# A change to a kernel

A Trainium2 kernel in raw Bass. Each change is traced through the code before it is run; then its result is given, and at the end why.

## The inputs

From the reference program:

~~~python
kernel_name = 'mk_gnn_preln_d4_gnn_r8_22ed6f'
~~~

The reference program's inputs, by name, type and shape:

~~~text
x: float32 [6250, 64]
src: int32 [200000]
dst: int32 [200000]
edge_attr_16: float32 [200000, 16]
edge_attr_8: float32 [200000, 8]
edge_weight: float32 [200000]
L0_gnn_W: float32 [3, 64, 64]
L0_gnn_b: float32 [3, 64]
L1_gnn_W1: float32 [64, 80]
L1_gnn_W2: float32 [64, 64]
L1_gnn_att_l: float32 [64]
L1_gnn_att_r: float32 [64]
L1_gnn_bias: float32 [64]
L1_gnn_ln_gamma: float32 [64]
L1_gnn_ln_beta: float32 [64]
L2_gnn_W1: float32 [136, 64]
L2_gnn_b1: float32 [64]
L2_gnn_W2: float32 [64, 64]
L2_gnn_b2: float32 [64]
L3_gnn_W: float32 [64, 64]
L3_gnn_attn_l: float32 [64]
L3_gnn_attn_r: float32 [64]
L3_gnn_bias: float32 [64]
~~~

## The kernel

This version passes the check below. Parts that the changes do not touch are left out, as marked.

~~~python
import math
from contextlib import ExitStack
import numpy as np
import concourse.bass as bass
from concourse import mybir
F32 = mybir.dt.float32
I32 = mybir.dt.int32
BF16 = mybir.dt.bfloat16
ALU = mybir.AluOpType
ACT = mybir.ActivationFunctionType
AX = mybir.AxisListType
P = 128
N_NODES = 6250
N_EDGES = 200000
D = 64
LAYERS = 3
D16, D8 = 16, 8
T = -(-N_NODES // P)
TP = -(-T // 4) * 4
# ... lines 20 to 25 stand in the diff
CA = 4
BODY_A = 8
NGR = KC // 2
NCH = NGR // BODY
# ... lines 30 to 34 left out
SCHED = 7
SCHED_A = 4
PAY = 32
NO_DST = 8192
W_AT, SRC_AT, DST_AT, E16_AT, E8_AT = 0, 1, 2, 3, 19
ROW = D + 1
NGA = KC // CA
# ... lines 42 to 45 left out
RING = 4
COLS = RING * 2 * BODY
ITER = NG // BODY
# ... lines 49 to 59 stand in the diff
NO_SCORE = -2.0 ** 60
BIG = 2.0 ** 100
START = 2.0 ** 90
# ... lines 63 to 66 left out
assert STEPS_N % 2 == 1 and KC % (2 * BODY) == 0 and NCH % RING == 1
assert NCH * BODY_A == NGA and (NCH - PEELED_A) % RING_A == 0 and NA - NGA <= RING_A * BODY_A - 2 * BODY_A
assert P * SCHED_A >= NA + BODY_A and NGA < 512 and ITER_A == NCH + 6
assert NG - NGR <= RING * BODY - BODY and NG - NGR >= T - 1
assert max(PLACED) * 2 * SLAB <= 512 and sum(PLACED) * 2 * SLAB == KC and KC % (2 * SLAB) == 0
assert NS * P >= N_EDGES and P * SCHED >= NG + BODY and NCH == ITER - 3
C_ID, C_TRI, C_IOTA, C_ONE, C_BIN, C_GRP = 0, P, 2 * P, 3 * P, 4 * P, 4 * P + NB
# ... lines 74 to 76 left out
C_ROW = C_MID + NB
# ... lines 78 to 81 left out
def need(eng, sem, value):
    if isinstance(value, int) and value <= 0:
        return
    eng.wait_ge(sem, value)
class Own:
    def __init__(self, eng, sem):
        self.eng, self.sem, self.n = eng, sem, 0
    def wait(self, back=0):
        need(self.eng, self.sem, self.n - back)
# ... lines 91 to 93 left out
def build(nc, d, out):
    with ExitStack() as ctx:
        def sb(name, shape, dt=F32):
            return ctx.enter_context(nc.sbuf_tensor(name, shape, dt))
        def sem(name):
            return ctx.enter_context(nc.semaphore(name))
        X = sb("X", [P, TP, D])
        MASK_END = CA * NA
        EB_END = MASK_END + BODY * 2 * D8
        G_START = max(EB_END, 7 * KC - COLS * ROW)
        UZ_START = G_START + COLS * ROW
# ... lines 105 to 111 left out
        G = area[:, G_START:UZ_START].rearrange("p (s c) -> p s c", c=ROW)
# ... lines 113 to 123 left out
        SRC = sb("SRC", [P, KC + 2 * BODY], I32)
# ... lines 125 to 127 left out
        bucket, mask, signs, rank, dst_raw, pos, pos_hi = (area[:, i * KC:(i + 1) * KC] for i in range(7))
# ... lines 129 to 137 left out
        slab = y_flat[:, 0:2 * SLAB * PAY].rearrange("p (h s c) -> p h s c", h=2, c=PAY)
        slab_pos = sb("slab_pos", [P, 2, SLAB], I32)
# ... lines 140 to 155 left out
        quads = sb("quads", [1, P * SCHED // 4], I32)
        const = sb("const", [P, C_ALL])
        ident, tri = const[:, C_ID:C_ID + P], const[:, C_TRI:C_TRI + P]
# ... lines 159 to 163 left out
        own_row = const[:, C_ROW:C_ROW + 1]
# ... lines 165 to 191 left out
        OHB = sb("OHB", [P, 8, 2, P], BF16)
        OH_A = OH[:, :, :, :].rearrange("p q s c -> p (q s c)").rearrange("p (q s c) -> p q s c", q=4, s=CA)
        OHB_A = OHB[:, :, :, :].rearrange("p q s c -> p (q s c)").rearrange("p (q s c) -> p q s c", q=4, s=CA)
        EL = sb("EL", [P, 8, CA])
# ... lines 196 to 222 left out
        chosen = sb("chosen", [P, ON_CHIP])
        code = OHB[:, :, :, :].rearrange("p q s c -> p (q s c)")[:, 0:ON_CHIP * P]
# ... lines 225 to 228 left out
        chosen_e = chosen[:, 0:ON_CHIP_E]
# ... lines 230 to 241 left out
        def tile_hot(t):
            at = t % SLOTS // 2 * (ON_CHIP * P)
            return tile_rows[t % 2][:, at:at + ON_CHIP * P]
# ... lines 245 to 247 left out
        bank = [ctx.enter_context(nc.psum_tensor(f"bank{i}", [P, 512], F32)) for i in range(8)]
        ps_x = [bank[0], bank[1]]
        ps_m = [bank[2], bank[7]]
        ps_e = [bank[3], bank[4]]
# ... lines 252 to 258 stand in the diff
        e8_items = nc.dram_tensor("e8_items", (P, NG * 2 * D8), F32).ap()
        packed_rows = packed.rearrange("p s c -> (p s) c")
        packed_groups = packed.rearrange("p (g s) c -> p g s c", s=2)
# ... lines 262 to 268 left out
        cleared, quads_made = sem("cleared"), sem("quads_made")
        e8_out = [sem("e8_out0"), sem("e8_out1")]
        e8_in, group_in, src_made, rows_here = sem("e8_in"), sem("group_in"), sem("src_made"), sem("rows_here")
        dve_done = sem("dve_done")
        counted, prefixes = sem("counted"), sem("prefixes")
        bucket_made, signs_summed = sem("bucket_made"), sem("signs_summed")
# ... lines 275 to 281 stand in the diff
        fn_arg, fn_res = sem("fn_arg"), sem("fn_res")
        mm_src, tr_ready = sem("mm_src"), sem("tr_ready")
        blocks_made = sem("blocks_made")
# ... lines 285 to 287 left out
        gathered = [[sem(f"gathered{h}_{q}") for q in range(BODY)] for h in (0, 1, 2)]
# ... lines 289 to 291 left out
        go = sem("go")
# ... lines 293 to 298 left out
        shift_ready, arg_ready, p_ready = sem("shift_ready"), sem("arg_ready"), sem("p_ready")
        zr_ready, agg_ready, acc_done = sem("zr_ready"), sem("agg_ready"), sem("acc_done")
        oht_ready, pre_ready, r_ready = sem("oht_ready"), sem("pre_ready"), sem("r_ready")
# ... lines 302 to 308 stand in the diff
        def n_items(n):
            return NA if PLAN[n][0] == ATT else NG
        ITEMS_BEFORE = [sum(n_items(m) for m in range(n)) for n in range(PASSES)]
        ROWS_BEFORE = [sum(NGA if PLAN[m][0] == ATT else NGR for m in range(n)) for n in range(PASSES + 1)]
        SHARED = {3: 0, 4: NA, 5: NA + NG}
        WINDOWS = {3: 0, 4: 2 * ITER_A + 1, 5: 2 * ITER_A + 1 + ITER}
        def fetched(n):
            return BODY - {GCN: ON_CHIP, MLP: ON_CHIP_E, ATT: 0}[PLAN[n][0]] // 2
# ... lines 317 to 324 stand in the diff
            if on_chip:
                with nc.Fori(1, NCH, engines=[eng.engine], hint_back_edge=True) as i:
                    body(None, i, True)
            with nc.Fori(NCH if on_chip else 1, ITER, engines=[eng.engine], hint_back_edge=True) as i:
# ... lines 329 to 332 left out
        def steps_a(eng, body, lag):
# ... lines 334 to 336 left out
            with nc.Fori(2, ITER_A, engines=[eng.engine], hint_back_edge=True) as i:
# ... lines 338 to 351 left out
        def values(eng, what, n, top):
            loads[0] += 1
            regs = [eng.alloc_register(f"v{loads[0]}_{j}") for j in range(n)]
            eng.load(regs, what)
            return [eng.snap(r, donate=True, min_val=0, max_val=top) for r in regs]
        def items_of(eng, i, back, top):
            return values(eng, sched[0:1, ds(i * BODY + (LAG - back), BODY + back)], BODY + back, top)
# ... lines 359 to 366 stand in the diff
        @block.sync
        def _(sp):
            sp.dma_start(const[:, :], d["constants"]).then_inc(s_const, 16)
            sp.dma_start(dst_raw, d["dst"]).then_inc(s_dst, 16)
# ... lines 371 to 386 left out
            sp.wait_ge(cleared, 1)
            for to, what in small_loads:
                sp.dma_start(to, what).then_inc(s_w, 16)
            sp.dma_start(gid, d["group_ids"]).then_inc(s_gid, 16)
            sp.dma_start(X[:, 0:T, :], d["x"]).then_inc(s_x, 16)
            sp.wait_ge(pos_made, 1)
            for h in range(2):
                sp.dma_start(slab[:, h, :, :], d["payload"][:, h * SLAB:(h + 1) * SLAB, :]).then_inc(slab_in[h], 16)
                sp.dma_start(slab_pos[:, h, :], pos[:, h * SLAB:(h + 1) * SLAB]).then_inc(slab_in[h], 16)
            for j in range(len(PLACED)):
                if j == TABLES_AT:
                    sp.wait_ge(sched_made, 2)
                    sp.dma_start(sched_d.rearrange("(p j) -> p j", p=P), sched_i[:, :]).then_inc(sched_stored, 16)
                    sp.wait_ge(sched_stored, 16)
                    sp.dma_start(sched[0:1, LAG:LAG + P * SCHED], sched_d.rearrange("(a n) -> a n", a=1)).then_inc(sched_loaded, 16)
                    sp.dma_start(sched_ad.rearrange("(p j) -> p j", p=P), sched_ai[:, :]).then_inc(sched_stored, 16)
                    sp.wait_ge(sched_stored, 32)
                    sp.dma_start(sched_a[0:1, LAG:LAG + P * SCHED_A], sched_ad.rearrange("(a n) -> a n", a=1)).then_inc(sched_loaded, 16)
# ... lines 405 to 411 stand in the diff
            for n in range(PASSES):
                sp.wait_ge(table_made, n + 1)
                sp.dma_start(table.rearrange("(p t) c -> p (t c)", p=P),
                             (Y if n else ACC)[:, :, :].rearrange("p t c -> p (t c)")).then_inc(table_stored, 16)
                def indices(i, h):
                    if n == 0:
                        sp.wait_ge(src_made, i + 1)
                    sp.dma_start(idx[:, h, :], SRC[:, ds(i * (2 * BODY) + BODY * h, BODY)]).then_inc(idx_ready[h], 16)
                def rows_of(i, last):
# ... lines 421 to 437 stand in the diff
                        else:
                            sp.wait_ge(taken_e, i + 1)
                        sp.sem_inc(rows_here, 1)
                for h in range(2):
                    indices(0, h)
                with sp.Fori(0, NCH - 1) as i:
                    rows_of(i, False)
                rows_of(NCH - 1, True)
            sp.wait_ge(out_made, 1)
            full = N_NODES // P
            sp.dma_start(out[0:full * P, :].rearrange("(t p) c -> p t c", p=P), X[:, 0:full, :]).then_inc(out_stored, 16)
            sp.dma_start(out[full * P:N_NODES, :], X[0:N_NODES - full * P, full, :]).then_inc(out_stored, 16)
# ... lines 450 to 463 stand in the diff
                pool.wait_ge(table_stored, 16 * (n + 1))
                def gathers(i, slot):
                    for h in range(2):
                        pool.wait_ge(idx_ready[h], i * 16 + 16 * (n * NCH + 1))
                        for q in range(BODY // 2 * h, min(BODY // 2 * (h + 1), fetched(n))):
                            if kind != ATT:
# ... lines 470 to 477 stand in the diff
                                    in_offset=bass.IndirectOffsetOnAxis(ap=idx[:, h, j:j + 1], axis=0),
                                ).then_inc(gathered[LANDS[n]][q], 16)
                if kind == ATT:
                    for c in range(PEELED_A):
                        gathers(c, c % RING_A)
                    with pool.Fori(0, (NCH - PEELED_A) // RING_A) as i:
                        for k in range(RING_A):
                            gathers(i * RING_A + (PEELED_A + k), (PEELED_A + k) % RING_A)
                    continue
                gathers(0, 0)
                with pool.Fori(0, NCH // RING) as i:
                    for k in range(RING):
                        gathers(i * RING + (k + 1), (k + 1) % RING)
        @block.vector
        def _(v):
# ... lines 493 to 503 left out
            def wide(tile):
                return tile[:, :].unsqueeze(2).to_broadcast([P, TP, D])
            def row_of(r):
                return rows[:, r, :].unsqueeze(1).to_broadcast([P, TP, D])
            A, R = small["arg"], small["res"]
            def reduce64(to, what):
                own.wait()
                own.count(v.tensor_reduce(to, what, AX.X, ALU.add))
# ... lines 512 to 530 left out
            own.count(v.memset(X[:, T:TP, :], 0.0))
            own.count(v.memset(sched[:, :], 0))
            own.count(v.memset(sched_a[:, :], 0))
            own.count(v.memset(SRC[:, KC:], 0))
            own.count(v.memset(rank, 0.0))
            own.count(v.tensor_copy(iota_b[:, :], iota))
            own.count(v.tensor_copy(ident_b[:, :], ident))
# ... lines 538 to 544 left out
            with v.Fori(0, low) as b:
# ... lines 546 to 580 left out
            def item_words(ks, cum_of, bits, top, to):
                n_j = ks.shape[-1]
                by_tile = [P, n_j, T]
                before = before_flat[:, 0:n_j * T].rearrange("p (j t) -> p j t", t=T)
                f0, f1 = sched_f[:, 0, 0:n_j], sched_f[:, 1, 0:n_j]
                tt(before, cum_of[:, 0:T].unsqueeze(1).to_broadcast(by_tile), ks.unsqueeze(2).to_broadcast(by_tile), ALU.is_le)
                reduce64(f0, before)
# ... lines 588 to 672 left out
            reduce64(we_low[:, 1:2], ident[:, P - 2 * D8:P])
# ... lines 674 to 694 left out
            tt(HB[:, :, :], rows[:, 0:LAYERS, :], h_["norm"][:, :].unsqueeze(2).to_broadcast([P, LAYERS, D]), ALU.mult)
# ... lines 696 to 716 left out
            def layer_input():
                standardize(U[:, :, :], X[:, :, :])
# ... lines 719 to 722 left out
            def each_step(evict):
# ... lines 724 to 726 left out
                for i in range(STEPS_N):
                    v.wait_ge(y_ready, STEPS_N * m + i + 1)
                    width = {3: D + 2, 4: 2 * D, 5: D, 6: D + 2}[m]
                    got = ps_ty[i % 2][:, 0:4 * width].rearrange("p (t c) -> p t c", t=4)
                    evict(slice(4 * i, 4 * i + 4), got).then_inc(y_copied, 1)
                v.wait_ge(y_copied, STEPS_N * (m + 1))
            def scaled(to, got, at):
                n = to.shape[-1]
                return v.tensor_tensor(to, got, small["a"][:, at].unsqueeze(2).to_broadcast([P, 4, n]), ALU.mult)
# ... lines 736 to 744 left out
            def run_pass(n):
                kind, kb = PLAN[n]
                gb = ITEMS_BEFORE[n]
                eb = SHARED.get(n)
                def weighted_one_hot(g, u, i, q, quad):
                    need(v, agg_ready, g + (gb - 7))
                    need_rows(v, n, quad, u, i)
# ... lines 752 to 755 left out
                def one_hot(g, u, q):
                    need(v, agg_ready, g + (gb - 7))
                    v.tensor_tensor(OHB[:, q, :, :], iota_b[:, :].unsqueeze(1).to_broadcast([P, 2, P]),
                                    DLw[:, 2 * u:2 * u + 2].unsqueeze(2).to_broadcast([P, 2, P]),
# ... lines 760 to 763 left out
                def choose(i, made=None):
                    need(v, code_spread, i + n * (NCH + 1))
                    at = i * (2 * BODY) + (2 * BODY - ON_CHIP)
                    if n == 0:
                        v.wait_ge(src_made, made)
                    move(chosen[:, :], SRC[:, ds(at, ON_CHIP)]).then_inc(chosen_ready, 1)
                def tile_hots(i, u):
# ... lines 771 to 788 stand in the diff
                    need(v, code_spread_e, i)
                    at = i * (2 * BODY) + (2 * BODY - ON_CHIP_E)
                    move(chosen_e, SRC[:, ds(at, ON_CHIP_E)]).then_inc(chosen_ready_e, 1)
                def tile_hots_e(i, u):
                    here = [t_ for t_ in range(u * TILES_A_STEP, min((u + 1) * TILES_A_STEP, T)) if t_ in even_tiles]
# ... lines 794 to 798 left out
                def take_rows_e(i):
                    v.wait_ge(tile_used_e, i * T + T)
                    need(v, h_done, i * (3 * BODY) + 3 * kb)
                    got = ps_rows_e[:, 0:6 * D].rearrange("p (s k c) -> p s c k", s=2, k=3)
                    q = BODY - 1
                    v.tensor_reduce(G[:, on_chip_col(i, q), 0:D], got, AX.X, ALU.add).then_inc(taken_e, 1)
# ... lines 805 to 827 left out
                def add_up(g, r, t):
# ... lines 829 to 831 left out
                    if kind == GCN:
# ... lines 833 to 836 left out
                lag = {GCN: 1, MLP: 7}[kind]
                def step(u, i, t, cols, quad, on_chip):
                    def live(back):
                        return not isinstance(i, int) or 0 <= BODY * i + u - back < NG
# ... lines 841 to 843 left out
                    if kind == MLP:
# ... lines 845 to 857 left out
                        if on_chip:
                            tile_hots_e(i, u)
                        if on_chip and u == 3:
                            choose_e(i + 1)
                        if on_chip and u == 13:
                            take_rows_e(i)
                        return
                    if on_chip:
                        tile_hots(i, u)
                    if live(0):
# ... lines 868 to 874 stand in the diff
                def split_attributes(i):
                    need(v, el_ready, i * BODY + eb)
                    v.wait_ge(e8_in, i * 16 + 16)
# ... lines 878 to 881 left out
                    v.tensor_copy(first, raw.unsqueeze(2).to_broadcast(three)).then_inc(split_done, 1)
# ... lines 883 to 885 left out
                    v.tensor_copy(second, e8_rest[:, :, :].unsqueeze(2).to_broadcast(three)).then_inc(split_done, 1)
                    v.wait_ge(split_done, e0 + 2)
                    v.tensor_tensor(last, e8_rest[:, :, :].unsqueeze(2).to_broadcast([P, BODY, 2, 2 * D8]),
                                    E8P[:, :, 1, :].unsqueeze(2).to_broadcast([P, BODY, 2, 2 * D8]),
                                    ALU.subtract).then_inc(split_done, 1)
                    v.wait_ge(split_done, e0 + 3)
                def windows(i):
                    if kind == GCN:
                        return
                    last = isinstance(i, int) and i == ITER
                    need(v, oh_ready, i * BODY + gb)
                    if not last:
                        if kind == MLP:
# ... lines 899 to 901 left out
                def body(u, i, on_chip):
                    for u in range(BODY) if u is None else [u]:
                        if u == 0:
# ... lines 905 to 907 left out
                            if kind != MLP:
                                body.quad = quads_of(v, i)
                        step(u, i, body.t, body.cols, body.quad, on_chip)
                body.quad = None
                body.made = lambda i: i + 2
                if kind == GCN:
                    choose(0, 1)
                if kind == MLP:
                    choose_e(0)
                clear_sums()
                if n > 0:
                    if n != 1:
                        steps(v, body, lag, on_chip=True)
# ... lines 921 to 927 left out
                    for lo, hi, on_chip in ((1, NCH, True), (NCH, ITER, False)):
                        with nc.Fori(lo, hi, engines=[v.engine], hint_back_edge=True) as i:
                            own.n = (i - lo) * UNPACK_A_OPS[0] + at0
                            unpack_a(i + 3)
                            body(None, i, on_chip)
# ... lines 933 to 946 left out
                with v.Fori(1, NCH - AHEAD) as i:
# ... lines 948 to 951 left out
                at0 = at0 + ops * (NCH - AHEAD - 1)
                body.made = lambda i: NCH
                for lo, hi, on_chip in ((NCH - AHEAD, NCH, True), (NCH, ITER - AHEAD, False)):
                    with v.Fori(lo, hi) as i:
                        own.n = (i - lo) * UNPACK_OPS + at0
                        unpack(i + AHEAD)
                        body(None, i, on_chip)
                    at0 = at0 + UNPACK_OPS * (hi - lo)
                own.n = at0
                with v.Fori(ITER - AHEAD, ITER) as i:
# ... lines 962 to 969 left out
            def att_pass(n):
                kb, gb, eb = PLAN[n][1], ITEMS_BEFORE[n], SHARED[n]
# ... lines 972 to 974 left out
                def own_scores(g, u, r, words):
                    need(v, v_ready, g * 2 + (2 * kb - 14))
                    if u % 4 == 0:
                        v.wait_ge(rows_here, (words[u + 3 + LAG] & 511) + (ROWS_BEFORE[n] + 1))
                    scores = GA_groups[:, bass.ds(words[u + LAG] & 63, 1), :, D].rearrange("p a s -> p (a s)")
                    v.tensor_tensor(EL[:, r, :], scores, own_score[:, ds(g * CA, CA)], ALU.add).then_inc(el_ready, 1)
                def one_hot(g, u, q):
                    need(v, oht_ready, g + (eb - 3))
                    v.tensor_tensor(OHB_A[:, q, :, :], iota_b[:, :].unsqueeze(1).to_broadcast([P, CA, P]),
                                    DLw[:, CA * u:CA * u + CA].unsqueeze(2).to_broadcast([P, CA, P]),
                                    ALU.not_equal).then_inc(oh_ready, 1)
                def largest(g, r):
                    v.wait_ge(x_ready, g + (kb + 1))
                    need(v, dm_done, g + (kb - 7))
                    v.tensor_reduce(sr["gm"][:, r:r + 1], ps_x[r % 2][:, :], AX.X, ALU.max).then_inc(a_done, 1)
# ... lines 990 to 1015 left out
                def exponents(g, r):
                    e0 = g * 3 + 3 * kb
                    v.wait_ge(of_edge, g + (kb + 1))
                    v.tensor_reduce(both[:, r % 2, :, :], ps_e[r % 2][:, 0:6 * CA].rearrange("p (s n k) -> p s n k", n=2, k=3),
                                    AX.X, ALU.add).then_inc(e_done, 1)
# ... lines 1021 to 1032 left out
                def weigh(g, r, slot):
                    v.wait_ge(p_ready, g + (kb + 1))
                    got = GA_groups[:, bass.ds(slot, 1), :, 0:D].rearrange("p a s c -> p (a s) c")
                    v.tensor_tensor(ZR_A[:, r % 2, :, 0:D], got,
                                    ZR_A[:, r % 2, :, D].unsqueeze(2).to_broadcast([P, CA, D]), ALU.mult).then_inc(zr_ready, 1)
# ... lines 1038 to 1044 left out
                def windows(i):
                    last = isinstance(i, int) and i == ITER_A
# ... lines 1047 to 1049 left out
                    need(v, last_made, i * BODY_A + (kb - 2) if not isinstance(i, int) or i > 0 else kb)
                    move(RESw[:, :], RES[:, ds(i * BODY_A, BODY_A + LAG)]).then_inc(win_done, 1)
                    v.wait_ge(win_done, i * 2 + (WINDOWS[n] + (1 if last else 2)))
                def step(u, i, words):
                    def live(back):
                        return not isinstance(i, int) or 0 <= BODY_A * i + u - back < NA
# ... lines 1056 to 1088 left out
                v.wait_ge(rows_here, ROWS_BEFORE[n + 1])
            def three_parts(parts, what, rest):
                own.wait()
                own.count(v.tensor_copy(parts[0], what))
                tt(rest, what, parts[0], ALU.subtract)
                own.wait()
                own.count(v.tensor_copy(parts[1], rest))
# ... lines 1096 to 1102 stand in the diff
            q_, r_, a_, b_, c_, e_, s_ = (nodes(small[k]) for k in ("q", "r", "a", "b", "c", "e", "s"))
            norm_to(r_, U[:, :, :])
            product_starts()
# ... lines 1106 to 1160 left out
            def layer_rows(layer, y):
                hb = HB[:, layer, :].unsqueeze(1).to_broadcast([P, TP, D])
# ... lines 1163 to 1179 left out
            def unpack(j):
                for h in range(2):
# ... lines 1182 to 1186 left out
                    tile_of = TI[:, ds((j * 2 + h) * half, half)].unsqueeze(2).to_broadcast([P, half, 2])
# ... lines 1188 to 1192 left out
            def sources(j):
# ... lines 1194 to 1196 left out
                own.count(v.tensor_scalar(itmp[:, 0, :], words, P - 1, None, ALU.bitwise_and))
# ... lines 1198 to 1202 left out
            def unpack_a(j):
                at_start = own.n
                for h in range(2):
# ... lines 1206 to 1210 left out
                    tile_of = TIA[:, ds((j * 2 + h) * half, half)].unsqueeze(2).to_broadcast([P, half, CA])
# ... lines 1212 to 1337 left out
            v.tensor_tensor(X[:, :, :], X[:, :, :], U[:, :, :], ALU.add).then_inc(out_made, 1)
        @block.scalar
        def _(a):
# ... lines 1341 to 1348 left out
            def node_product(m, n, evict, between, func=ACT.Copy):
# ... lines 1350 to 1353 left out
                def copied(i, b):
                    a.wait_ge(y_ready, STEPS_N * m + i + 1)
                    got = ps_ty[b][:, 0:4 * n].rearrange("p (t c) -> p t c", t=4)
                    evict(slice(4 * i, 4 * i + 4), got).then_inc(y_copied, 1)
# ... lines 1358 to 1364 left out
            def rows_evicted(y, squares):
                def evict(at, got):
                    a.activation(y[:, at, 0:D], got[:, :, 0:D], ACT.Copy)
                    a.activation(dot[:, at], got[:, :, D], ACT.Copy)
                    return a.activation(squares[:, at, 0:D], got[:, :, 0:D], ACT.Square)
# ... lines 1370 to 1377 left out
            def att_pass(n):
                kb, gb, eb = PLAN[n][1], ITEMS_BEFORE[n], SHARED[n]
                sr = small_ring
                def weights(g, r):
# ... lines 1382 to 1387 left out
                    a.activation(sr["dm"][:, r:r + 1], sr["a2"][:, r:r + 1], ACT.Relu, scale=-1.0, bias=last).then_inc(dm_done, 1)
# ... lines 1389 to 1391 left out
                def matrices(g, q, r):
# ... lines 1393 to 1395 left out
                    for c in range(CA):
                        o = a.activation(V_A[:, r % 2, c, :], OHB_A[:, q, c, :], ACT.Identity, scale=-BIG,
                                         bias=EL[:, r, c:c + 1])
# ... lines 1399 to 1401 left out
                    a.activation(OH_A[:, q, :, :], OHB_A[:, q, :, :], ACT.Identity, scale=-1.0, bias=ones[:, 0:1])
                    a.wait_ge(mt_ready, g + (eb + 1))
                    need(a, of_edge, g + (kb - 3))
                    a.activation(OHT_A[:, r % 4, :, :], ps_m[r % 2][:, :].rearrange("p (s c) -> p s c", s=CA),
                                 ACT.Identity, scale=-1.0, bias=ones[:, 0:1]).then_inc(oht_ready, 1)
                def body(u, i):
                    for u in range(BODY_A) if u is None else [u]:
                        if not isinstance(i, int) or 0 <= BODY_A * i + u - 1 < NA:
                            matrices(i * BODY_A + (u - 1), (u - 1) % 4, (u - 1) % 8)
                        if not isinstance(i, int) or 0 <= BODY_A * i + u - 3 < NA:
                            weights(i * BODY_A + (u - 3), (u - 3) % 8)
                steps_a(a, body, 3)
            def mlp_pass(n):
                kb, eb = PLAN[n][1], SHARED[n]
                n_a, n_v = len(odd_tiles), len(even_tiles)
                def codes(i):
# ... lines 1418 to 1420 left out
                    a.activation(code_e, ps_code_e[:, 0:ON_CHIP_E * P], ACT.Identity, bias=own_row).then_inc(code_ready_e, 1)
                def tiles(i, u):
                    here = [t_ for t_ in range(u * TILES_A_STEP, min((u + 1) * TILES_A_STEP, T)) if t_ in odd_tiles]
                    if here and u == 0:
                        a.wait_ge(code_ready_e, i + 1)
                    for tile in here:
                        need(a, tile_used_e, i * T + max(tile - RING_E + 1, 0))
                        a.activation(tile_hot_e(tile), code_e, ACT.Square, scale=-1.0, bias=bins[:, tile:tile + 1]).then_inc(squared_e, 1)
                    for tile in here:
                        a.wait_ge(squared_e, i * n_a + (odd_tiles.index(tile) + 1))
                        a.activation(tile_hot_e(tile), tile_hot_e(tile), ACT.Relu, scale=-1.0, bias=ones[:, 0:1]).then_inc(tile_made_e, 1)
                def transposed(g, r):
                    a.wait_ge(mt_ready, g + (eb + 1))
                    need(a, pre_ready, g + (kb - 7))
                    a.activation(OHT[:, r, :], ps_m[r % 2][:, 0:GE], ACT.Identity)
# ... lines 1436 to 1441 left out
                def body(u, i, on_chip, last=False):
                    if u is None or u == 0:
                        body.quad = quads_of(a, i)
                    for u in range(BODY) if u is None else [u]:
                        if not isinstance(i, int) or 0 <= BODY * i + u - 1 < NG:
                            if u > 0:
                                need_rows(a, n, body.quad, u - 1, i)
# ... lines 1449 to 1451 left out
                        if on_chip:
# ... lines 1453 to 1458 left out
                a.wait_ge(quads_made, 1)
# ... lines 1460 to 1466 left out
                with nc.Fori(1, NCH, engines=[a.engine], hint_back_edge=True) as i:
                    body(None, i, True)
                with nc.Fori(NCH, ITER - 1, engines=[a.engine], hint_back_edge=True) as i:
                    body(None, i, False)
                for u in range(BODY):
                    body(u, ITER - 1, False, last=True)
                body(0, ITER, False, last=True)
# ... lines 1474 to 1481 stand in the diff
                    code_made(n, i)
            def second_pass():
                half = BODY_A // 2
# ... lines 1485 to 1498 left out
                with a.Fori(1, NCH) as i:
                    fetch(i + 4)
                    code_made(1, i + 1)
                for j in range(NCH + 4, ITER_A):
                    fetch(j)
            def first_pass():
# ... lines 1505 to 1516 left out
                        at = ds((j * 2 + h) * (half * 2 * D8), half * 2 * D8)
                        a.dma_start(e8_items[:, at].rearrange("p (s c) -> p s c", c=D8),
                                    pack_buf[h][:, :, E8_AT:E8_AT + D8]).then_inc(e8_out[h], 16)
# ... lines 1520 to 1527 stand in the diff
                for j in range(AHEAD + 1):
                    fetch_groups(j + 1) if j < AHEAD else None
# ... lines 1530 to 1541 left out
                with a.Fori(1, NCH - AHEAD - 1) as i:
                    each(i, True)
                with a.Fori(NCH - AHEAD - 1, NCH) as i:
# ... lines 1545 to 1547 left out
            for j in range(ACT_BINS + 1):
                b = NB - ACT_BINS - 1 + j
                need(a, signs_summed, j - 1)
                a.activation(signs[:, j % 2, :], bucket, ACT.Sign, scale=-1.0, bias=mids[:, b:b + 1],
# ... lines 1552 to 1584 left out
        def _(pe):
# ... lines 1586 to 1591 left out
            pe.matmul(ps_x[1][:, 8:8 + D16], att_l[:, :].to_broadcast([D, P]), W1_1[:, D:D + D16], start=True, stop=True)
            pe.matmul(ps_x[1][:, 32:34], W3T[:, :, :].rearrange("p h c -> p (h c)"), att3[:, :], start=True,
                      stop=True).then_inc(w_small, 1)
            def node_product(m, weight, n, source=U):
                def transposed(i, b):
                    need(pe, ut_ready, STEPS_N * m + i - 1)
                    for k in range(2):
                        pair = source[:, 4 * i + 2 * k:4 * i + 2 * k + 2, :].rearrange("p t c -> p (t c)")
                        o = pe.matmul(ps_tt[b][:, k * P:(k + 1) * P], pair, ident, start=True, stop=True)
# ... lines 1601 to 1618 left out
                o.then_inc(agg_ready, 1)
            def gcn_pass(n):
                def spread(i):
# ... lines 1622 to 1642 stand in the diff
                    if u is None or u == 0:
                        body.cols = Slots(items_of(pe, i, 0, TOP))
                    for u in range(BODY) if u is None else [u]:
                        g = i * BODY + u
                        if on_chip:
                            rows_from_table(i, u)
                        if on_chip and u == 13:
# ... lines 1650 to 1653 left out
                steps(pe, body, 0, on_chip=True)
            def with_tiles(step):
                def body(u, i, on_chip):
                    if u is None:
                        t = Tiles(items_of(pe, i, LAG, TOP), 10)
                        for u in range(BODY):
                            step(u, i, t, on_chip)
                    else:
                        if u == 0:
                            body.t = Tiles(items_of(pe, i, LAG, TOP), 10)
                        step(u, i, body.t, on_chip)
# ... lines 1665 to 1671 left out
            def att_pass(n):
                kb, gb, eb = PLAN[n][1], ITEMS_BEFORE[n], SHARED[n]
# ... lines 1674 to 1679 left out
                def matrix(g, r):
                    need(pe, a_done, g * 3 + (3 * kb - 5))
                    for c in range(CA):
                        if c % 2 == 0:
                            pe.wait_ge(v_ready, g * 2 + (2 * kb + 1 + c // 2))
                        o = pe.transpose(ps_x[r % 2][:, c * P:(c + 1) * P], V_A[:, r % 2, c, :], ident)
# ... lines 1686 to 1699 left out
                def body(u, i):
                    for u in range(BODY_A) if u is None else [u]:
                        def live(back):
                            return not isinstance(i, int) or 0 <= BODY_A * i + u - back < NA
# ... lines 1704 to 1713 left out
            def mlp_pass(n):
                kb, eb = PLAN[n][1], SHARED[n]
# ... lines 1716 to 1737 left out
                def step(u, i, t, on_chip):
                    def live(back):
                        return not isinstance(i, int) or 0 <= BODY * i + u - back < NG
# ... lines 1741 to 1748 left out
                    if on_chip:
                        rows_from_table_e(i, u)
                    if on_chip and u == 6:
# ... lines 1752 to 1840 left out
~~~

## The check

Each version is built for the chip and then run in the instruction-level simulator with its race detector on. The run must end, and the outputs must be finite and agree with the reference within bounds. A version can fail by a data race, a semaphore race, a deadlock, NaN or inf, wrong values, a read of memory that it has not written, or a refusal by the build. The simulator fills memory that was never written with NaN and refuses most reads of bytes that still belong to an earlier tile.

## Change 1, to the kernel above

~~~diff
--- before.py
+++ after.py
@@ -20,6 +20,7 @@
 NB = T + 1
 KC = -(-N_EDGES // (P * 32)) * 32
 SLAB = 16
+LANES = 4
 GE = 2 * P
 BODY = 16
 LAG = 8
@@ -49,11 +50,10 @@
 PASSES = 6
 PIECE = BODY
 AHEAD = 2
-ON_CHIP = 5
+ON_CHIP = 4
 ON_CHIP_E = 2
 RING_E = 7
-SLOTS = 6
-TILES_C = 5
+SLOTS = 8
 TILES_A_STEP = 4
 STEPS_N = TP // 4
 PAD_TILES = TP - T
@@ -252,7 +252,7 @@
         ps_a = [bank[5], bank[6]]
         ps_tt = [bank[5], bank[0]]
         ps_ty = [bank[6], bank[1]]
-        ps_code = [bank[4][:, c * P:(c + 1) * P] for c in range(4)] + [bank[1][:, 0:P]]
+        ps_code = bank[4]
         ps_rows = [bank[2], bank[3], bank[7], bank[0]]
         ps_code_e, ps_rows_e = bank[1], bank[0]
         packed = nc.dram_tensor("packed", (P, NS, PAY), F32).ap()
@@ -275,7 +275,7 @@
         sched_made, sched_stored, sched_loaded = sem("sched_made"), sem("sched_stored"), sem("sched_loaded")
         pos_made = sem("pos_made")
         slab_in = [sem("slab_in0"), sem("slab_in1")]
-        scattered = [sem("scattered0"), sem("scattered1")]
+        scattered = [sem(f"scattered{lane}") for lane in range(LANES)]
         pack_in = [sem("pack_in0"), sem("pack_in1")]
         unpacked = sem("unpacked")
         w_small = sem("w_small")
@@ -302,7 +302,7 @@
         out_made, out_stored = sem("out_made"), sem("out_stored")
         chosen_ready, code_spread, code_ready = sem("chosen_ready"), sem("code_spread"), sem("code_ready")
         tile_ready, tile_used = sem("tile_ready"), sem("tile_used")
-        taken = [sem(f"taken{k}") for k in range(3)]
+        taken = [sem(f"taken{k}") for k in range(ON_CHIP // 2)]
         GCN, ATT, MLP = "gcn", "att", "mlp"
         PLAN = [(GCN, 0), (GCN, NG), (GCN, 2 * NG), (ATT, 0), (MLP, 0), (ATT, NA)]
         SLOPES = {3: 0.01, 5: 0.2}
@@ -317,8 +317,6 @@
         LANDS = [0, 0, 0, 1, 2, 1]
         def landed(n):
             return 32 * NCH * LANDS[:n].count(LANDS[n])
-        def row_place(c):
-            return (2, 0) if c == 0 else ((c - 1) // 2, (c - 1) % 2 * 3 * D)
         def steps(eng, body, lag, on_chip=False):
             for u in range(BODY):
                 body(u, 0, on_chip)
@@ -359,8 +357,8 @@
         def quads_of(eng, i):
             return values(eng, quads[0:1, ds(i * (BODY // 4), BODY // 4 + 1)], BODY // 4 + 1, NGR - 1)
         def need_rows(eng, n, quad, u, i):
-            if u % 4 == 1 or (u == 0 and isinstance(i, int)):
-                eng.wait_ge(rows_here, (quad[(u + 3) // 4] & 1023) + (ROWS_BEFORE[n] + 1))
+            if u % 4 == 2 or (u == 0 and isinstance(i, int)):
+                eng.wait_ge(rows_here, (quad[(u + 2) // 4 if u else 0] & 1023) + (ROWS_BEFORE[n] + 1))
         def ds(start, size):
             return slice(start, start + size) if isinstance(start, int) else bass.ds(start, size)
         block = ctx.enter_context(nc.Block())
@@ -405,7 +403,8 @@
                 sp.wait_ge(pos_made, j + 1)
                 with sp.Fori(max(sum(PLACED[:j]), 1), sum(PLACED[:j + 1])) as i:
                     for h in range(2):
-                        sp.wait_ge(scattered[h], i * (16 * SLAB))
+                        for lane in range(LANES):
+                            sp.wait_ge(scattered[lane], i * (32 * SLAB // LANES) + 16 * SLAB // LANES * (h - 1))
                         at = i * (2 * SLAB) + h * SLAB
                         sp.dma_start(slab[:, h, :, :], d["payload"][:, bass.ds(at, SLAB), :]).then_inc(slab_in[h], 16)
                         sp.dma_start(slab_pos[:, h, :], pos[:, bass.ds(at, SLAB)]).then_inc(slab_in[h], 16)
@@ -421,17 +420,11 @@
                     for h in range(2):
                         end = min(BODY // 2 * (h + 1), fetched(n))
                         for q in range(BODY // 2 * h, end):
-                            if PLAN[n][0] == GCN and q == end - 1 and h == 1:
-                                sp.wait_ge(gathered[LANDS[n]][q], i * 16 + (landed(n) // 2 + 16))
-                                continue
                             sp.wait_ge(gathered[LANDS[n]][q], i * 32 + (landed(n) + 32))
                             if PLAN[n][0] != ATT or q % 2 == 1:
                                 sp.sem_inc(rows_here, 1)
                         if not last:
                             indices(i + 1, h)
-                    if PLAN[n][0] == GCN:
-                        sp.wait_ge(taken[2], i + (n * NCH + 1))
-                        sp.sem_inc(rows_here, 1)
                     for q in range(fetched(n), BODY):
                         if PLAN[n][0] == GCN:
                             sp.wait_ge(taken[q - fetched(n)], i + (n * NCH + 1))
@@ -450,14 +443,20 @@
             sp.wait_ge(out_stored, 32)
         @block.gpsimd
         def _(pool):
-            with pool.Fori(0, KC // (2 * SLAB)) as i:
+            def scatters(i):
                 for h in range(2):
                     pool.wait_ge(slab_in[h], i * 32 + 32)
                     pool.sem_inc(go, 1)
                     for c in range(SLAB):
+                        lane = c % LANES
+                        need(pool, scattered[lane], i * (2 * SLAB // LANES * 16) + (SLAB // LANES * h + c // LANES) * 16)
+                        pool.sem_inc(go, 1)
                         pool.indirect_dma_start(
                             out=packed_rows, out_offset=bass.IndirectOffsetOnAxis(ap=slab_pos[:, h, c:c + 1], axis=0),
-                            in_=slab[:, h, c, :], in_offset=None).then_inc(scattered[h], 16)
+                            in_=slab[:, h, c, :], in_offset=None).then_inc(scattered[c % LANES], 16)
+            scatters(0)
+            with pool.Fori(1, KC // (2 * SLAB)) as i:
+                scatters(i)
             for n, (kind, kb) in enumerate(PLAN):
                 used, before_n, each, late = {GCN: (agg_ready, ITEMS_BEFORE[n], 1, 0), ATT: (zr_ready, kb, 1, 0),
                                               MLP: (h_done, kb, 3, 2)}[kind]
@@ -470,8 +469,13 @@
                                 need(pool, used, i * (BODY * each) + ((before_n + q - BODY + 1) * each - late))
                             elif q % 2 == 0:
                                 need(pool, used, i * BODY_A + (before_n + q // 2 - 2 * BODY_A + 1))
+                            before = q - 2 if q >= 2 else q - 2 + fetched(n)
+                            alone = kind == GCN and ON_CHIP % 2 == 1 and before == fetched(n) - 1
+                            each_chunk = 16 if alone else 32
+                            need(pool, gathered[LANDS[n]][before],
+                                 i * each_chunk + (landed(n) * each_chunk // 32 + (each_chunk if q >= 2 else 0)))
                             pool.sem_inc(go, 1)
-                            for c in range(1 if kind == GCN and q == fetched(n) - 1 else 2):
+                            for c in range(2):
                                 j = 2 * q - BODY * h + c
                                 pool.indirect_dma_start(
                                     out=(GA if kind == ATT else G)[:, slot * 2 * BODY + 2 * q + c, :], out_offset=None, in_=table,
@@ -771,18 +775,16 @@
                     j = i * T + n * NCH * T
                     if u == 0:
                         v.wait_ge(code_ready, i + (n * (NCH + 1) + 1))
-                    for tile in range(u * TILES_C, min((u + 1) * TILES_C, T)):
+                    for tile in range(u * TILES_A_STEP, min((u + 1) * TILES_A_STEP, T)):
                         need(v, tile_used, j + max(tile - SLOTS + 1, 0))
                         v.tensor_scalar(tile_hot(tile), code, float(tile), None, ALU.is_equal).then_inc(tile_ready, 1)
                 def take_rows(i):
                     v.wait_ge(tile_used, i * T + (n * NCH * T + T))
                     need(v, agg_ready, i * BODY + gb)
-                    for k in range(2):
+                    for k in range(ON_CHIP // 2):
+                        q = BODY - ON_CHIP // 2 + k
                         got = ps_rows[k][:, 0:6 * D].rearrange("p (s k c) -> p s c k", s=2, k=3)
-                        v.tensor_reduce(G[:, on_chip_col(i, BODY - 2 + k), 0:D], got, AX.X, ALU.add).then_inc(taken[k], 1)
-                    got = ps_rows[2][:, 0:3 * D].rearrange("p (s k c) -> p s c k", s=1, k=3)
-                    at = ds((i & (RING - 1)) * (2 * BODY) + (2 * BODY - ON_CHIP), 1)
-                    v.tensor_reduce(G[:, at, 0:D], got, AX.X, ALU.add).then_inc(taken[2], 1)
+                        v.tensor_reduce(G[:, on_chip_col(i, q), 0:D], got, AX.X, ALU.add).then_inc(taken[k], 1)
                 def on_chip_col(i, q):
                     return ds((i & (RING - 1)) * (2 * BODY) + 2 * q, 2)
                 def choose_e(i):
@@ -868,7 +870,7 @@
                         weighted_one_hot(g, u, i, u % 8, quad)
                     if on_chip and u == 10:
                         choose(i + 1, body.made(i))
-                    if on_chip and u == 11:
+                    if on_chip and u == 13:
                         take_rows(i)
                     if live(lag):
                         add_up(g - lag, (u - lag) % 8, t[u - lag + LAG])
@@ -1096,7 +1098,7 @@
                 tt(parts[2], rest, parts[1], ALU.subtract)
             v.wait_ge(sched_loaded, 32)
             words_of = sched[0:1, LAG:LAG + P * SCHED].rearrange("a (n f) -> a n f", f=4)
-            v.tensor_scalar(quads[0:1, :], words_of[:, :, 0], 1023, None, ALU.bitwise_and).then_inc(quads_made, 1)
+            v.tensor_scalar(quads[0:1, :], words_of[:, :, 1], 1023, None, ALU.bitwise_and).then_inc(quads_made, 1)
             v.wait_ge(quads_made, 1)
             v.wait_ge(s_x, 16)
             layer_input()
@@ -1474,8 +1476,7 @@
             def code_made(n, i):
                 a.wait_ge(code_spread, i + (n * (NCH + 1) + 1))
                 need(a, tile_ready, i * T + n * NCH * T)
-                a.activation(code[:, 0:4 * P], bank[4][:, :], ACT.Identity, bias=own_row)
-                a.activation(code[:, 4 * P:5 * P], ps_code[4], ACT.Identity, bias=own_row).then_inc(code_ready, 1)
+                a.activation(code, ps_code[:, 0:ON_CHIP * P], ACT.Identity, bias=own_row).then_inc(code_ready, 1)
             def codes(n):
                 code_made(n, 0)
                 with a.Fori(1, NCH + 1) as i:
@@ -1520,8 +1521,8 @@
                 def fetch_groups(j):
                     need(a, src_made, j)
                     a.dma_start(group_rows, packed[:, ds(j * (2 * BODY), 2 * BODY), :]).then_inc(group_in, 16)
-                for h in range(2):
-                    a.wait_ge(scattered[h], KC // (2 * SLAB) * 16 * SLAB)
+                for h in range(LANES):
+                    a.wait_ge(scattered[h], KC // LANES * 16)
                 fetch_groups(0)
                 a.wait_ge(first_rows, 1)
                 fetch(0)
@@ -1622,21 +1623,20 @@
                     pe.wait_ge(chosen_ready, i + (n * (NCH + 1) + 1))
                     need(pe, code_ready, i + n * (NCH + 1))
                     for c in range(ON_CHIP):
-                        o = pe.matmul(ps_code[c], chosen[:, c:c + 1].to_broadcast([P, P]), ident,
+                        o = pe.matmul(ps_code[:, c * P:(c + 1) * P], chosen[:, c:c + 1].to_broadcast([P, P]), ident,
                                       start=True, stop=True)
                     o.then_inc(code_spread, 1)
                 def rows_from_table(i, u):
                     if u == 0:
-                        for k in range(3):
+                        for k in range(ON_CHIP // 2):
                             need(pe, taken[k], i + n * NCH)
-                    for tile in range(u * TILES_C, min((u + 1) * TILES_C, T)):
+                    for tile in range(u * TILES_A_STEP, min((u + 1) * TILES_A_STEP, T)):
                         pe.wait_ge(tile_ready, i * T + (n * NCH * T + tile + 1))
                         for c in range(ON_CHIP):
-                            k, at = row_place(c)
-                            o = pe.matmul(ps_rows[k][:, at:at + 3 * D],
+                            o = pe.matmul(ps_rows[c // 2][:, c % 2 * 3 * D:(c % 2 + 1) * 3 * D],
                                           tile_hot(tile)[:, c * P:(c + 1) * P],
                                           table_parts[:, tile, :, :].rearrange("p k c -> p (k c)"),
-                                          start=tile == 0 and at == 0, stop=tile == T - 1 and (k == 2 or at > 0))
+                                          start=tile == 0 and c % 2 == 0, stop=tile == T - 1 and c % 2 == 1)
                         o.then_inc(tile_used, 1)
                 spread(0)
                 def body(u, i, on_chip):
~~~

### Trace

1. Hunks in order.
 - Constants: LANES=4 is new, ON_CHIP goes 5→4, SLOTS 6→8, TILES_C is removed.
 - `ps_code` becomes all of bank 4.
 - `scattered` becomes four semaphores; `taken` goes from three to two; `row_place` is removed.
 - `need_rows` waits at u%4==2 instead of 1.
 - sync: the waits before slab reloads, and `rows_of` without the single-column case.
 - gpsimd: scatters are chained per lane, gathers wait on the gather two back, and both columns are always fetched.
 - vector: four tile one-hots per step, `take_rows` over two banks at u==13, and quads taken from word 1.
 - scalar: one `activation` for the code, and four final lane waits.
 - tensor: `spread` and `rows_from_table` on bank 4 and banks 2 and 3.

2. Constants. KC = 49·32 = 1568, T = 49, TP = 52, NCH = 49, NGR = 784. The assert `NG - NGR <= RING * BODY - BODY` bounds the extra items by 48, and `>= T - 1` fixes 48, so NG = 832 and ITER = 52. `fetched` for GCN is 16−4//2 = 14, where 16−5//2 also gave 14. Previously column 27 was made on chip; now columns 28..31 are, and q=13 fetches both 26 and 27. Every column of the slot has exactly one writer.

3. Scatter lanes. Each half gives a lane 4 DMAs of 16, so 64, and each trip gives 128. Pool waits for `i*128 + (4*h + c//4)*16`, which is the sum of all earlier DMAs of that lane. At i=0, h=0, c=0 it is 0 and skipped; at c=4 it is 16; at i=1, h=1, c=15 it is 128+112 = 240. Each lane therefore has one DMA in flight, which answers the Trainium skill's DMA warning that two DMAs sharing a semaphore can fill each other's count.

4. Can the sync engine reload a slab half too early? It waits for `i*128 + 64*(h-1)` on all four lanes. At i=1, h=0 this is 64, the end of half 0 of trip 0; at h=1 it is 128, the end of trip 0. At i=48 the values are 6080 and 6144. Half 1's increments reach the same semaphore, but chaining makes them later than the threshold, so none substitutes for a half-0 DMA. The final scalar wait is 392·16 = 6272 = 49·128. No stall arises: each of the sync engine's waits concerns scatters whose slab loads it has already issued.

5. Gather chain. For q≥2 the wait is `i*32 + landed + 32` on q−2, both columns of this chunk. For q=0,1 in GCN it is on q=12,13 with `i*32 + landed`, the previous chunk. `alone` is false because ON_CHIP is even. With n=1, i=0, landed=1568, which pass 0 delivered in full, including q=13 now at 32 per chunk. MLP uses 13 and 14 of 15, ATT 14 and 15 of 16; for n=5, landed is 1568 for one earlier ATT pass. All waits look back in Pool's own order.

6. `rows_of`. GCN increments `rows_here` 14 times for gathered groups, then twice after `taken[0]` and `taken[1]`: 16 per chunk, 784 per pass, matching ROWS_BEFORE. `indices(i+1, h)` is issued before the `taken` waits, so Pool can go on.

7. Does the shifted `need_rows` leave items unguarded? quads[k] now holds item 4k+1. At u=2 index 1 is item 5, u=6 gives 9, u=10 gives 13, u=14 gives 17. So u=2 guards items 2..5 and u=14 guards 14..17, which includes items 0 and 1 of the next chunk. A peeled chunk at u=0 takes index 0, item 1. Coverage is complete since groups rise with items. ACT in MLP calls it with u−1 and gets the same cover.

8. Does a wait need something its own engine makes later? A group is never above its item. At u=10 the target is at most group 16i+13, count 16i+14, which needs gathers only. At u=14 it is up to group 16i+17 and needs `taken` for chunk i; `take_rows(i)` ran at u=13. Gathering that group needs agg_ready of at least 16i+17−15 = 16i+2, far behind item 14. In MLP, ACT stops at item 14 for item 17; the former pair was item 13 and item 16, the same distance, and `take_rows_e` is at u=13 on another engine. The final chunk looks at item 833, inside 896 words.

9. Tile hots. Four per step put tiles 0..48 at u=0..12, the last alone at u=12. `take_rows` at u=13 needs tile_used of (i+1)·49; PE does tile 48 at u=12 before item 12 and needs only that tile hot. With `t % 8 // 2` and t%2 there are eight distinct slots; tile t waits for tile t−8 used. Each parity needs 4·512 = 2048 elements against 3·640 = 1920. The definition of `tile_rows` is left out, so its capacity is unseen.

10. PSUM rows. Banks 2 and 3 hold two 192-column regions each, 384 of 512. Only c%2==0 at tile 0 starts; the Trainium skill's PSUM page says this clears the whole bank's bits, so c%2==1 overwrites first and adds afterwards. PE's matmul order keeps that start first. u=0 waits for both `taken` from the previous chunk, and the DVE read waits for the last matmul, so PE and DVE do not share a bank at once. `take_rows` writes columns 28 and 30 onward after agg_ready ≥ 16i; the old slot's last item is 16(i−4)+15+48 = 16i−1, so that overwrite is safe.

11. Code. Four 128-column matmuls fill exactly 512 words of bank 4. `code` is 512 of OHB's 2048 bf16 elements, so the activation shapes match. `spread(i+1)` waits for code_ready of chunk i before writing the bank, and ACT waits for all 49 tile_ready before overwriting `code`. `chosen` is four wide, from SRC column 28 of the chunk. The move from two activations to one keeps one increment.

12. Weighing. The riskiest new access is the DVE wait at u=14 on on-chip rows; `if on_chip and u == 13:` issues their making beforehand, and u=10 stops at group 13. Lane counts, gather counts and bank starts close with numbers. The unseen size of `tile_rows` is the remaining doubt. The forecast is that the check is met.

Verdict before the run: it passes the check (chance of passing: 83 in 100).

### Result

The version passed the check.

## Why change 1 passed

A near version failed with a semaphore race:

~~~text
SemaphoreRace: Pool (I-905) waits for semaphore $126 scattered0 >= 16, which can be met by Pool (I-890) (incremented it to 16) and also by Pool (I-899) (incremented it to 64): on hardware the wait may pass after either.
~~~

From that version to this one:

~~~diff
--- before.py
+++ after.py
@@ -21,4 +21,5 @@
 KC = -(-N_EDGES // (P * 32)) * 32
 SLAB = 16
+LANES = 4
 GE = 2 * P
 BODY = 16
@@ -275,5 +276,5 @@
         pos_made = sem("pos_made")
         slab_in = [sem("slab_in0"), sem("slab_in1")]
-        scattered = [sem("scattered0"), sem("scattered1")]
+        scattered = [sem(f"scattered{lane}") for lane in range(LANES)]
         pack_in = [sem("pack_in0"), sem("pack_in1")]
         unpacked = sem("unpacked")
@@ -403,5 +404,6 @@
                 with sp.Fori(max(sum(PLACED[:j]), 1), sum(PLACED[:j + 1])) as i:
                     for h in range(2):
-                        sp.wait_ge(scattered[h], i * (16 * SLAB))
+                        for lane in range(LANES):
+                            sp.wait_ge(scattered[lane], i * (32 * SLAB // LANES) + 16 * SLAB // LANES * (h - 1))
                         at = i * (2 * SLAB) + h * SLAB
                         sp.dma_start(slab[:, h, :, :], d["payload"][:, bass.ds(at, SLAB), :]).then_inc(slab_in[h], 16)
@@ -442,15 +444,18 @@
         @block.gpsimd
         def _(pool):
-            with pool.Fori(0, KC // (2 * SLAB)) as i:
+            def scatters(i):
                 for h in range(2):
                     pool.wait_ge(slab_in[h], i * 32 + 32)
                     pool.sem_inc(go, 1)
                     for c in range(SLAB):
-                        if c > 3:
-                            pool.wait_ge(scattered[h], i * (16 * SLAB) + 16 * (c - 3))
-                            pool.sem_inc(go, 1)
+                        lane = c % LANES
+                        need(pool, scattered[lane], i * (2 * SLAB // LANES * 16) + (SLAB // LANES * h + c // LANES) * 16)
+                        pool.sem_inc(go, 1)
                         pool.indirect_dma_start(
                             out=packed_rows, out_offset=bass.IndirectOffsetOnAxis(ap=slab_pos[:, h, c:c + 1], axis=0),
-                            in_=slab[:, h, c, :], in_offset=None).then_inc(scattered[h], 16)
+                            in_=slab[:, h, c, :], in_offset=None).then_inc(scattered[c % LANES], 16)
+            scatters(0)
+            with pool.Fori(1, KC // (2 * SLAB)) as i:
+                scatters(i)
             for n, (kind, kb) in enumerate(PLAN):
                 used, before_n, each, late = {GCN: (agg_ready, ITEMS_BEFORE[n], 1, 0), ATT: (zr_ready, kb, 1, 0),
@@ -1517,6 +1522,6 @@
                     need(a, src_made, j)
                     a.dma_start(group_rows, packed[:, ds(j * (2 * BODY), 2 * BODY), :]).then_inc(group_in, 16)
-                for h in range(2):
-                    a.wait_ge(scattered[h], KC // (2 * SLAB) * 16 * SLAB)
+                for h in range(LANES):
+                    a.wait_ge(scattered[h], KC // LANES * 16)
                 fetch_groups(0)
                 a.wait_ge(first_rows, 1)
~~~

The easiest place to break was the scatter loop, where many Pool DMAs add to a shared semaphore. `need(pool, scattered[lane], ...)` before each scatter makes it wait for the sum of all earlier DMAs of its lane: 16 at c=4, then 32 at c=8, 64 at the start of half 1, 128 at trip 1. At most one DMA per lane is then in flight, so each value has one possible source.

The near version put a whole half on `scattered[h]` and waited from c=4 for `16 * (c - 3)`. Scatters 0 to 3 were all in flight then. The message shows it: I-905 waits for `scattered0 >= 16`, which I-890 (16) or I-899 (64) can meet. Likely these are the first and fourth scatters, and I-905 the wait at c=4.

The rule comes from the message; the Trainium skill's DMA page agrees: DMAs in flight on one semaphore fill each other's count. The sync engine's thresholds, 64 and 128 at i=1, and the final 6272 were recounted for lanes and fall at ends of halves.

In the near version that wait only spaced out scatters; its reload waits asked for full totals, so wrong data on a chip does not follow (not run).

The trace in hindsight. The forecast was right. Step 3 decided it: one DMA in flight per lane, with 16 and 240 recounted correctly; step 4's 64, 128, 6080, 6144 and 6272 also hold. The gather values of step 5, the 784 of step 6 and the quad items of step 7 recount the same.

Step 12 names the u=14 row wait as the riskiest access, while the near run failed in the scatters that step 3 had closed. Step 9 left the capacity of `tile_rows` open because its definition is left out; the pass settles that doubt for the simulator.

To carry over. When DMAs are throttled by a count on a shared semaphore, check that each wait asks for the sum of every DMA issued on it so far, or that each DMA it leaves out is ordered after the wait or after all those it counts; otherwise a wait for part of that sum can be met by several of them.
